# A change to a kernel

A Trainium2 kernel in raw Bass. Each change is traced through the code before it is run; then its result is given, and at the end why.

## The inputs

From the reference program:

~~~python
kernel_name = 'mk_adj_resnorm_d2_adj_64_b86e5b'
_drawn_inputs = setup_inputs
def setup_inputs(seed: int = 0):
    np.random.seed(seed)
    _w = jnp.asarray
    def _rec_inputs():
        import jax
        import jax.numpy as jnp
        _gk = jax.random.key(seed)
        x = -9.806e-05 + 1 * jax.random.normal(jax.random.fold_in(_gk, 1), (8192, 64), jnp.float32)
        _a = jax.random.bernoulli(jax.random.fold_in(_gk, 2), 0.00195312, (8192, 8192))
        adj = _a.astype(jnp.int32)
        return x, adj
    x, adj = _rec_inputs()
    def _L0_gnn_setup():
        import jax, jax.numpy as jnp
        import numpy as np
        ALPHA = 0.2
        NEG_BIG = -9000000000000000.0
        key = jax.random.key(seed)
        k1, k2, k3, k4, k5 = jax.random.split(key, 5)
        N, M, F_in, F_out = (8192, 8192, 64, 64)
        item_embs = jax.random.normal(k1, (N, F_in), dtype=jnp.float32)
        entity_embs = jax.random.normal(k2, (M, F_in), dtype=jnp.float32)
        adj = jax.random.randint(k3, (N, M), 0, 2, dtype=jnp.int32)
        W = jax.random.normal(k4, (F_in, F_out), dtype=jnp.float32)
        a = jax.random.normal(k5, (2 * F_out, 1), dtype=jnp.float32)
        return {'item_embs': item_embs, 'entity_embs': entity_embs, 'adj': adj, 'W': W, 'a': a}
    _L0_gnn_all = _L0_gnn_setup()
    _L0_gnn_in = {k: v for k, v in _L0_gnn_all.items() if k in ('entity_embs', 'W', 'a', )}
    del _L0_gnn_all
    def _L1_gnn_setup():
        import jax, jax.numpy as jnp
        import numpy as np
        N = 20000
        F = 64
        O = 64
        key = jax.random.key(seed)
        k1, k2, k3 = jax.random.split(key, 3)
        x = jax.random.normal(k1, (N, F), dtype=jnp.float32)
        adj = jax.random.randint(k2, (N, N), 0, 2, dtype=jnp.int32)
        stdv = float(np.sqrt(6.0 / (2 * F + O)))
        weight = jax.random.uniform(k3, (2 * F, O), dtype=jnp.float32, minval=-stdv, maxval=stdv)
        bias = jnp.zeros((O,), dtype=jnp.float32)
        return {'x': x, 'adj': adj, 'weight': weight, 'bias': bias}
    _L1_gnn_all = _L1_gnn_setup()
    _L1_gnn_in = {k: v for k, v in _L1_gnn_all.items() if k in ('weight', 'bias', )}
    del _L1_gnn_all
    return {
        "x": x,
        "adj": adj,
        "L0_gnn_entity_embs": _L0_gnn_in["entity_embs"],
        "L0_gnn_W": _L0_gnn_in["W"],
        "L0_gnn_a": _L0_gnn_in["a"],
        "L1_gnn_weight": _L1_gnn_in["weight"],
        "L1_gnn_bias": _L1_gnn_in["bias"],
    }
def setup_inputs(seed=0):
    import zlib
    import numpy as np
    out = dict(_drawn_inputs(seed))
    spreads = {'L1_gnn_bias': (0.0, 0.1)}
    factors = {}
    for name, (base, spread) in spreads.items():
        noise = np.random.default_rng([zlib.crc32(name.encode()), seed]).standard_normal(out[name].shape)
        drawn = base * np.exp(spread * noise) if base else spread * noise
        out[name] = jnp.asarray(drawn.astype(out[name].dtype))
    for name, factor in factors.items():
        out[name] = (out[name] * factor).astype(out[name].dtype)
    return out
~~~

## The kernel

This version passes the check below. Parts that the changes do not touch are left out, as marked.

~~~python
from contextlib import ExitStack
import concourse.bass as bass
from concourse import mybir
F32 = mybir.dt.float32
BF16 = mybir.dt.bfloat16
F16 = mybir.dt.float16
I16 = mybir.dt.int16
I32 = mybir.dt.int32
FP8 = mybir.dt.float8e4
ALU = mybir.AluOpType
ACT = mybir.ActivationFunctionType
AX = mybir.AxisListType
RMAX = bass.bass_isa.ReduceOp.max
P = 128
N = 8192
F = 64
TILES = N // P
IB = 1024
BLOCKS = N // IB
IT = IB // P
PAIR = 2
PAIRS = 4
OCT = PAIR * PAIRS
UNIT = 32
OPU = UNIT // OCT
OPB = TILES // OCT
OCTS = BLOCKS * OPB
RING = 6
PW = PAIR * IB
FE = F + 1
XW = 2 * F + 2
XU = 2 * F + 1
BIG = float(2 ** 17)
SLOPE = 0.2
REST = 1.0 - SLOPE
CODES = 32760.0
LO = 2048.0
EPS = 1e-5
FREE = 2
HALF = 512
def gnn_program(nc, x_t, adj_t, ent_t, w_t, a_col, wt1, bias1, out):
    s_row = nc.dram_tensor("s_row", (TILES, P), F32, kind="Internal").ap()
    edges = nc.dram_tensor("edges", (OCTS * PAIRS, P, PW // 2), I16, kind="Internal").ap()
    x16_d = nc.dram_tensor("x16_d", (BLOCKS, P, IT * XW), F16, kind="Internal").ap()
    x1_d = nc.dram_tensor("x1_d", (BLOCKS, P, IT * F), F32, kind="Internal").ap()
    ctx = ExitStack()
    with ctx:
        def sb(name, shape, dt):
            return ctx.enter_context(nc.sbuf_tensor(name, shape, dt))
        def sem(name):
            return ctx.enter_context(nc.semaphore(name))
        off = sb("off", [P, RING * OCT * IB], BF16)
# ... lines 53 to 56 left out
        prob = sb("prob", [P, 2, IB], F32)
        ent = sb("ent", [P, TILES, FE], F32)
        s_bc = sb("s_bc", [P, 2 * IB], F32)
        rows = sb("rows", [3, 2, IB], BF16)
# ... lines 61 to 63 left out
        t_hi = sb("t_hi", [P, TILES], F32)
        ident = sb("ident", [P, P], F32)
        ident16 = sb("ident16", [P, P], BF16)
        negbig = sb("negbig", [P, P], BF16)
        onesr = sb("onesr", [3, P], BF16)
# ... lines 69 to 73 left out
        mom = sb("mom", [P, 8, IT], F32)
# ... lines 75 to 79 left out
        maxes = sb("maxes", [P, 2, IT], F32)
        decay = sb("decay", [P, IT], F32)
        acc0 = sb("acc0", [P, IT, FE], F32)
        acc1 = sb("acc1", [P, IT, FE], F32)
        xblk = sb("xblk", [P, IT, F], F32)
        ya = sb("ya", [P, IT, F], F32)
        yb = sb("yb", [P, IT, F], F32)
# ... lines 87 to 93 left out
        e_all = off[:, 2 * TILES * F:4 * TILES * F].bitcast(F32).rearrange("p (t f) -> p t f", f=F)
        tmp = off[:, 4 * TILES * F:6 * TILES * F].bitcast(F32).rearrange("p (t f) -> p t f", f=F)
        EW = OCT * IB
        edge2 = off[:, 0:OPB * EW // 2].bitcast(FP8).rearrange("p (v n) -> p v n", v=OPB)
        x16_all = adjb[:, 0:3, :].rearrange("p a b -> p (a b)")[:, 0:TILES * XW // 2].bitcast(F16)\
            .rearrange("p (b t w) -> p b t w", b=BLOCKS, t=IT)
        bestf = cand[:, :].bitcast(F32)
        agg = ent[:, 0:18, :].rearrange("p a b -> p (a b)")[:, 0:9 * XU].rearrange("p (t w) -> p t w", t=9)
        nx = prob[:, 0, :].rearrange("p (t w) -> p t w", t=IT)
        nxT = prob[:, 1, :]
        ps = ctx.enter_context(nc.psum_tensor("ps", [P, 8, HALF], F32))
        score = [ps[:, 2 * n:2 * n + 2, :].rearrange("p a b -> p (a b)") for n in range(2)]
        sums = ps[:, 4:6, 0:4 * FE].rearrange("p a (t w) -> p a t w", t=4)
        sums_flat = ps[:, 4:6, 0:4 * FE]
        turn = ps[:, 6:8, :].rearrange("p a (t w) -> p (a t) w", w=P)
        turn16 = ps[0:3 * IT, 6, 0:HALF].bitcast(BF16)[:, 0:P]
        agg_ps = [ps[:, 3 * n:3 * n + 3, 0:3 * XU] for n in range(2)]
# ... lines 111 to 121 left out
        sbc_ld = sem("sbc_ld")
# ... lines 123 to 129 left out
        oct_done = sem("oct_done")
# ... lines 131 to 133 left out
        epi_a = sem("epi_a")
# ... lines 135 to 140 left out
        rows_ld = sem("rows_ld")
        rows_due = sem("rows_due")
        shift_in = sem("shift_in")
        decay_in = sem("decay_in")
        relu_in = sem("relu_in")
        score_in = sem("score_in")
        prob_in = sem("prob_in")
        sums_free = sem("sums_free")
        xblk_ld = sem("xblk_ld")
        elu_in = sem("elu_in")
        elu_out = sem("elu_out")
        var_in = sem("var_in")
# ... lines 153 to 155 left out
        x1_st = sem("x1_st")
        x1_free = sem("x1_free")
        e2_ld = [sem(f"e2_ld{v}") for v in range(OPB)]
        x2_ld = [sem(f"x2_ld{b}") for b in range(BLOCKS)]
        e2_used = sem("e2_used")
        agg_free = sem("agg_free")
        nx_ld = sem("nx_ld")
        nx_in = sem("nx_in")
        nx_x_in = sem("nx_x_in")
# ... lines 165 to 168 left out
        out_st = sem("out_st")
        block = ctx.enter_context(nc.Block())
        def whole(ap):
            return ap.rearrange("a p n -> (a p) n")
        def over_f(ap):
            return ap.unsqueeze(2).to_broadcast([P, IT, F])
        def over_t(ap):
            return ap.unsqueeze(1).to_broadcast([P, IT, F])
        def pair_of(o, k):
            return off[:, bass.ds((o % RING) * (OCT * IB) + k * PW, PW)]
        def edge_load(sp, b, v):
            sp.dma_start(edge2[:, v, :].bitcast(I16).rearrange("p (k n) -> p k n", k=PAIRS),
                         edges[bass.ds(b * (OPB * PAIRS) + v * PAIRS, PAIRS)]
                         .rearrange("k p n -> p k n")).then_inc(e2_ld[v], 16)
        @block.sync
        def _(sp):
            sp.dma_start(e_all, ent_t.rearrange("p (t f) -> p t f", f=F)).then_inc(ld_in, 16)
            sp.dma_start(w_s[:], w_t).then_inc(ld_in, 16)
            sp.dma_start(a_s[:], a_col).then_inc(ld_in, 16)
# ... lines 188 to 201 left out
            for k in range(PAIRS):
                sp.wait_ge(pair_done, (OCTS - 1) * PAIRS + k + 1)
                sp.dma_start(edges[(OCTS - 1) * PAIRS + k], edge[:, k, :].bitcast(I16)).then_inc(edge_st[k], 16)
            for b in range(BLOCKS):
                if b == BLOCKS - 1:
                    sp.wait_ge(oct_done, OCTS)
                    for k in range(PAIRS):
                        sp.wait_ge(edge_st[k], 16 * OCTS)
                    for v in range(OPB):
                        edge_load(sp, 0, v)
                sp.wait_ge(x16_st, 16 * (b + 1))
                sp.dma_start(x16_all[:, b], x16_d[b].rearrange("p (t w) -> p t w", t=IT)).then_inc(x2_ld[b], 16)
            with sp.Fori(1, BLOCKS) as b:
                for v in range(OPB):
                    sp.wait_ge(e2_used, (b - 1) * OPB + (v + 1))
                    edge_load(sp, b, v)
        @block.gpsimd
        def _(pool):
# ... lines 220 to 258 left out
            def block_of(b, more):
                load_rows(b, 0)
                if more:
                    pool.wait_ge(sbc_ld, b * 16 + 16)
                    pool.wait_ge(oct_done, b * OPB)
                    load_s(b + 1)
                load_rows(b, 1)
                finish_x1(b - 1)
                load_x(b)
            with pool.Fori(1, BLOCKS - 1) as b:
                block_of(b, True)
            block_of(BLOCKS - 1, False)
            finish_x1(BLOCKS - 1)
            pool.wait_ge(x1_st, 16 * BLOCKS)
            for b in range(BLOCKS):
                pool.wait_ge(var_in, BLOCKS + b + 1)
                pool.tensor_tensor(mom[:, 7, :], mom[:, 6, :], half[:, :], ALU.pow).then_inc(var_out, 1)
        @block.vector
        def _(dve):
            V = nc.vector
            at = [0]
            def link(ins, sem_, base=0):
                at[0] += 1
                ins.then_inc(sem_, 1)
                dve.wait_ge(sem_, base + at[0])
            V.memset(a_bc[:].rearrange("p a b -> p (a b)"), 1.0).then_inc(prep, 1)
            V.memset(onesr[:], 1.0).then_inc(prep, 1)
            V.memset(ones[:], 1.0).then_inc(prep, 1)
            V.memset(ent[:, :, F:FE], 1.0).then_inc(prep, 1)
            V.memset(x16[:, :, 2 * F:2 * F + 1], 1.0).then_inc(prep, 1)
            V.memset(x16[:, :, 2 * F + 1:XW], 0.0).then_inc(prep, 1)
            V.memset(sums_flat, 0.0).then_inc(sums_free, 1)
            at[0] = 6
            dve.wait_ge(pool_c, 3)
            V.tensor_scalar(negbig[:], ident[:], -BIG, None, ALU.mult).then_inc(prep, 1)
            V.tensor_copy(ident16[:], ident[:]).then_inc(prep, 1)
            at[0] = 8
            dve.wait_ge(prep, 8)
# ... lines 297 to 302 left out
            def over_tiles(ap):
                return ap.unsqueeze(1).to_broadcast([P, TILES, F])
# ... lines 305 to 323 left out
            link(V.tensor_scalar(t_hi[:], t_lo[:], REST, None, ALU.mult), prep)
            V.tensor_scalar(t_lo[:], t_lo[:], SLOPE, None, ALU.mult).then_inc(const_in, 1)
            dve.wait_ge(pe_prep, 3)
            link(V.tensor_scalar(mean_e[:], ps[:, 6, 2 * F:3 * F], 1.0 / N, None, ALU.mult), prep)
            def sweep_a(o, c, oo, ring_free=True, first=False):
                if ring_free:
                    dve.wait_ge(oct_done, o - (RING - 1))
                for k in range(PAIRS):
                    if not first:
                        dve.wait_ge(edge_st[k], o * 16)
                    dve.wait_ge(adj_ld[k], o * 16 + 16)
                    pair = pair_of(o, k)
                    V.tensor_scalar(pair, adjb[:, k, :], 0.0, None, ALU.is_le).then_inc(off_in, 1)
                    V.tensor_scalar(edge[:, k, :], adjb[:, k, :], 1.0, None, ALU.is_equal,
                                    saturate=False).then_inc(pair_done, 1)
                    dve.wait_ge(off_in, o * PAIRS + (k + 1))
                    if not first or k:
                        dve.wait_ge(best_up, o * PAIRS + k)
                    for n in range(PAIR):
                        tile_off = off[:, bass.ds((o % RING) * (OCT * IB) + (k * PAIR + n) * IB, IB)]
                        jt = (c * OPU + oo) * OCT + (k * PAIR + n)
                        V.tensor_scalar(cand[:, n * IB:(n + 1) * IB], tile_off, 0.0,
                                        code[:, bass.ds(jt, 1)], ALU.is_equal, ALU.mult).then_inc(cand_in, 1)
                    dve.wait_ge(cand_in, o * OCT + (k + 1) * PAIR)
                    V.tensor_tensor(best[:], best[:], cand[:], ALU.max).then_inc(best_up, 1)
            STATS = 8
            def stats(b, c):
                u = 2 * b + c
                at[0] = 0
                def step(ins):
                    link(ins, stat_step, u * STATS)
                dve.wait_ge(best_up, (u + 1) * (OPU * PAIRS))
                V.tensor_tensor(bestf, best[:, 0:IB], best[:, IB:PW], ALU.max).then_inc(best_in, 1)
                dve.wait_ge(best_T, u + 1)
                step(V.tensor_reduce(stat[:, 0, :], turn, AX.X, ALU.max))
                step(V.tensor_scalar(stat[:, 1, :], stat[:, 0, :], small[:, 5:6], small[:, 7:8],
                                     ALU.mult, ALU.add))
                s_b = s_col[:, bass.ds(b * IT, IT)]
                step(V.tensor_tensor(stat[:, 2, :], stat[:, 1, :], s_b, ALU.add))
                step(V.scalar_tensor_tensor(maxes[:, c, :], stat[:, 2, :], SLOPE, stat[:, 2, :],
                                            ALU.mult, ALU.max))
                step(V.scalar_tensor_tensor(stat[:, 3, :], s_b, SLOPE, maxes[:, c, :],
                                            ALU.mult, ALU.subtract))
                step(V.tensor_copy(parts[:, 0, :], stat[:, 3, :]))
                step(V.tensor_tensor(stat[:, 4, :], stat[:, 3, :], parts[:, 0, :], ALU.subtract))
                step(V.tensor_copy(parts[:, 1, :], stat[:, 4, :]))
                V.tensor_tensor(parts[:, 2, :], stat[:, 4, :], parts[:, 1, :], ALU.subtract).then_inc(parts_in, 1)
                if c == 1:
                    V.tensor_tensor(shift[:], maxes[:, 0, :], maxes[:, 1, :], ALU.subtract).then_inc(shift_in, 1)
                dve.wait_ge(parts_T, u + 1)
                if not (isinstance(u, int) and u == 0):
                    dve.wait_ge(rows_ld, u * 16)
                V.tensor_copy(partT[:, :], turn16).then_inc(partT_in, 1)
                assert at[0] == STATS
            def evac0(b):
                dve.wait_ge(oct_done, b * OPB + OPU)
                V.tensor_copy(acc0[:, :, :].rearrange("p (a t) w -> p a t w", a=2), sums).then_inc(epi_a, 1)
                dve.wait_ge(epi_a, b + 1)
                V.memset(sums_flat, 0.0).then_inc(sums_free, 1)
            EPI = 16
            def evac1(b, zero):
                at[0] = 0
                def step(ins):
                    link(ins, epi_step, b * EPI)
                dve.wait_ge(decay_in, b + 1)
                step(V.tensor_tensor(acc0[:, :, :], acc0[:, :, :],
                                     decay[:, :].unsqueeze(2).to_broadcast([P, IT, FE]), ALU.mult))
                dve.wait_ge(oct_done, b * OPB + OPB)
                step(V.tensor_tensor(acc1[:, :, :].rearrange("p (a t) w -> p a t w", a=2), sums,
                                     acc0[:, :, :].rearrange("p (a t) w -> p a t w", a=2), ALU.add))
                if zero:
                    V.memset(sums_flat, 0.0).then_inc(sums_free, 1)
                else:
                    for n in range(2):
                        dve.wait_ge(prob_in, BLOCKS * TILES + FREE)
                        V.memset(agg_ps[n], 0.0).then_inc(agg_free, 1)
                den = acc1[:, :, F:FE].rearrange("p t o -> p (t o)")
                step(V.tensor_scalar(mom[:, 0, :], den, 0.0, None, ALU.is_equal))
                step(V.tensor_tensor(mom[:, 1, :], den, mom[:, 0, :], ALU.add))
                step(V.reciprocal(mom[:, 2, :], mom[:, 1, :]))
                dve.wait_ge(x1_free, b + 1)
                step(V.tensor_tensor(ya[:], acc1[:, :, 0:F], over_f(mom[:, 2, :]), ALU.mult))
                step(V.tensor_tensor(yb[:], over_t(mean_e[:]), over_f(mom[:, 0, :]), ALU.mult))
                step(V.tensor_tensor(ya[:], ya[:], yb[:], ALU.add))
                dve.wait_ge(xblk_ld, b * 16 + 16)
                step(V.tensor_tensor(ya[:], ya[:], xblk[:], ALU.add))
                V.tensor_scalar(yb[:], ya[:], 0.0, None, ALU.min).then_inc(elu_in, 1)
            def norm(step, b):
                step(V.tensor_reduce(mom[:, 3, :], ya[:], AX.X, ALU.add))
# ... lines 413 to 418 left out
            def layer0_end(b):
                at[0] = 9
                def step(ins):
                    link(ins, epi_step, b * EPI)
                dve.wait_ge(elu_out, b + 1)
                step(V.scalar_tensor_tensor(ya[:], ya[:], 0.0, yb[:], ALU.max, ALU.add))
                step(V.scalar_tensor_tensor(ya[:], ya[:], -1.0, xblk[:], ALU.add, ALU.add))
                norm(step, b)
                V.tensor_tensor(ya[:], ya[:], over_f(mom[:, 7, :]), ALU.mult).then_inc(epi_b, 1)
                dve.wait_ge(epi_b, b * 3 + 1)
                V.tensor_copy(x16[:, :, 0:F], ya[:]).then_inc(epi_b, 1)
                dve.wait_ge(epi_b, b * 3 + 2)
                V.tensor_tensor(yb[:], ya[:], x16[:, :, 0:F], ALU.subtract).then_inc(epi_b, 1)
                dve.wait_ge(epi_b, b * 3 + 3)
                V.tensor_scalar(x16[:, :, F:2 * F], yb[:], LO, None, ALU.mult).then_inc(x16_in, 1)
                assert at[0] == EPI
            def clear_best(b):
                V.memset(best[:].bitcast(I32), 0).then_inc(best_clear, 1)
                dve.wait_ge(best_clear, b + 1)
# ... lines 438 to 442 left out
            for oo in range(OPU):
                sweep_a(OPU + oo, 1, oo, OPU + oo >= RING)
            stats(0, 1)
            def block_of(b):
                clear_best(b)
                sweep_a(b * OPB, 0, 0, True)
                evac0(b - 1)
                with dve.Fori(1, OPU) as oo:
                    sweep_a(b * OPB + oo, 0, oo, True)
                stats(b, 0)
                sweep_a(b * OPB + OPU, 1, 0, True)
                evac1(b - 1, True)
                with dve.Fori(1, OPU) as oo:
                    sweep_a(b * OPB + OPU + oo, 1, oo, True)
                stats(b, 1)
                layer0_end(b - 1)
            with dve.Fori(1, BLOCKS) as b:
                block_of(b)
            last = BLOCKS - 1
            evac0(last)
            evac1(last, False)
            layer0_end(last)
            FIN = 10
            def layer1_end(b, n, more):
                at[0] = 0
                def step(ins):
                    link(ins, fin_step, b * FIN)
                dve.wait_ge(e2_used, (b + 1) * OPB)
                step(V.tensor_copy(agg.rearrange("p (a t) w -> p a (t w)", a=3), agg_ps[n]))
                if more:
                    V.memset(agg_ps[n], 0.0).then_inc(agg_free, 1)
                step(V.reciprocal(mom[:, 0, :], agg[:, 0:IT, 2 * F:XU].rearrange("p t o -> p (t o)")))
                if b == 0:
                    dve.wait_ge(x1_st, 16 * BLOCKS)
                else:
                    dve.wait_ge(out_st, b * 16)
                step(V.scalar_tensor_tensor(ya[:], agg[:, 0:IT, F:2 * F], 1.0 / LO, agg[:, 0:IT, 0:F],
                                            ALU.mult, ALU.add))
                V.tensor_tensor(nx[:, :, 0:F], ya[:], over_f(mom[:, 0, :]), ALU.mult).then_inc(nx_in, 1)
                dve.wait_ge(y_ps, b + 1)
                step(V.tensor_tensor(ya[:], ps[:, 6, :].rearrange("p (t f) -> p t f", f=F), xblk[:], ALU.add))
                step(V.tensor_tensor(ya[:], ya[:], over_t(bias_s[:]), ALU.add))
                norm(step, b + BLOCKS)
                V.tensor_tensor(ya[:], ya[:], over_f(mom[:, 7, :]), ALU.mult).then_inc(out_in, 1)
                assert at[0] == FIN
            dve.wait_ge(ld_w, 32)
            for b in range(BLOCKS):
                layer1_end(b, b % 2, b + 2 < BLOCKS)
        @block.scalar
        def _(act):
            A = nc.scalar
            def octet(b, c, oo):
                o = b * OPB + (c * OPU + oo)
                srow = s_bc[:, bass.ds((b % 2) * IB, IB)]
                def relu(t):
                    jt = (c * OPU + oo) * OCT + t
                    act.wait_ge(prob_in, o * OCT + (t + 1))
                    A.activation(score[t % 2], srow, ACT.Relu, scale=REST,
                                 bias=t_hi[:, bass.ds(jt, 1)]).then_inc(relu_in, 1)
                relu(0)
                for t in range(OCT):
                    if t + 1 < OCT:
                        relu(t + 1)
                    jt = (c * OPU + oo) * OCT + t
                    act.wait_ge(score_in, o * OCT + (t + 1))
                    A.activation(prob[:, t % 2, :], score[t % 2], ACT.Exp,
                                 bias=t_lo[:, bass.ds(jt, 1)]).then_inc(prob_in, 1)
            def exp_decay(b):
                act.wait_ge(shift_in, b + 1)
                A.activation(decay[:], shift[:], ACT.Exp).then_inc(decay_in, 1)
            def exp_elu(b):
                act.wait_ge(elu_in, b + 1)
                A.activation(yb[:], yb[:], ACT.Exp).then_inc(elu_out, 1)
            def block_of(b, elu):
                act.wait_ge(sbc_ld, b * 16 + 16)
                with act.Fori(0, OPU // 2) as oo:
                    octet(b, 0, oo)
                if elu:
                    exp_elu(b - 1)
                with act.Fori(OPU // 2, OPU) as oo:
                    octet(b, 0, oo)
                exp_decay(b)
                with act.Fori(0, OPU) as oo:
                    octet(b, 1, oo)
            act.sem_inc(prob_in, FREE)
            act.wait_ge(const_in, 3)
            act.wait_ge(pe_prep, 4)
            block_of(0, False)
            with act.Fori(1, BLOCKS) as b:
                block_of(b, True)
            exp_elu(BLOCKS - 1)
            act.wait_ge(x1_st, 16 * BLOCKS)
            for b in range(BLOCKS):
                if b:
                    act.wait_ge(out_in, b)
                    act.dma_start(out[b - 1], ya[:].rearrange("p t f -> p (t f)")).then_inc(out_st, 16)
                act.dma_start(xblk[:].rearrange("p t f -> p (t f)"), x1_d[b]).then_inc(nx_ld, 16)
                act.wait_ge(nx_ld, 16 * (b + 1))
                A.copy(nx[:, :, F:2 * F], xblk[:]).then_inc(nx_x_in, 1)
                act.wait_ge(nx_T, b + 1)
                A.copy(nxT, turn.rearrange("p t w -> p (t w)")).then_inc(nxT_in, 1)
            act.wait_ge(out_in, BLOCKS)
            act.dma_start(out[BLOCKS - 1], ya[:].rearrange("p t f -> p (t f)")).then_inc(out_st, 16)
            act.wait_ge(out_st, 16 * BLOCKS)
        @block.tensor
        def _(pe):
            M = nc.tensor.matmul
# ... lines 550 to 564 left out
            def turn_best(u):
                pe.wait_ge(best_in, u + 1)
                for t in range(IT):
                    ins = nc.tensor.transpose(turn[:, t, :], bestf[:, t * P:(t + 1) * P], ident[:, :])
                ins.then_inc(best_T, 1)
            def turn_parts(u):
                pe.wait_ge(parts_in, u + 1)
                nc.tensor.transpose(turn16, parts[:, :, :].rearrange("p k t -> p (k t)"),
                                    ident16[:, :]).then_inc(parts_T, 1)
            def octet(b, c, oo, then):
                o = b * OPB + (c * OPU + oo)
                def add(t):
                    if t == 0:
                        pe.wait_ge(rows_ld, (2 * b + c) * 16 + 16)
                    pe.wait_ge(relu_in, o * OCT + (t + 1))
                    for h in range(2):
                        M(score[t % 2][:, h * HALF:(h + 1) * HALF], negbig[:, :],
                          off[:, bass.ds((o % RING) * (OCT * IB) + t * IB + h * HALF, HALF)],
                          start=False, stop=True, skip_group_check=True)
                    for h in range(2):
                        ins = M(score[t % 2][:, h * HALF:(h + 1) * HALF], onesr[:, :],
                                rows[:, c, h * HALF:(h + 1) * HALF], start=False, stop=True,
                                skip_group_check=True)
                    ins.then_inc(score_in, 1)
                def weigh(t):
                    if t == 0:
                        pe.wait_ge(sums_free, 2 * b + c + 1)
                    pe.wait_ge(prob_in, o * OCT + (t + 1 + FREE))
                    jt = (c * OPU + oo) * OCT + t
                    for n in range(IT):
                        ins = M(sums[:, n // 4, n % 4, :], prob[:, t % 2, n * P:(n + 1) * P],
                                ent[:, bass.ds(jt, 1), :].rearrange("p a w -> p (a w)"),
                                start=False, stop=True, skip_group_check=True)
                    if t == OCT - 1:
                        ins.then_inc(oct_done, 1)
                add(0)
                for t in range(OCT):
                    if t + 1 < OCT:
                        add(t + 1)
                    weigh(t)
                    if t in then:
                        then[t]()
            def unit(b, c, more):
                u = 2 * b + c
                with pe.Fori(0, OPU - 1) as oo:
                    octet(b, c, oo, {})
                octet(b, c, OPU - 1, {1: lambda: turn_best(u + 1), 4: lambda: turn_parts(u + 1)} if more else {})
            turn_best(0)
            turn_parts(0)
            with pe.Fori(0, BLOCKS - 1) as b:
                unit(b, 0, True)
                unit(b, 1, True)
            unit(BLOCKS - 1, 0, True)
            unit(BLOCKS - 1, 1, False)
            def edges_of(b, n, then):
                pe.wait_ge(agg_free, b + 1)
                for v in range(OPB):
                    pe.wait_ge(e2_ld[v], b * 16 + 16)
                    pe.wait_ge(x2_ld[v], 16)
                    for t in range(OCT):
                        for m in range(IT):
                            ins = M(agg_ps[n][:, m // 3, (m % 3) * XU:(m % 3 + 1) * XU],
                                    edge2[:, v, t * IB + m * P:t * IB + (m + 1) * P],
                                    x16_all[:, v, t, 0:XU], start=False, stop=True, skip_group_check=True)
                    ins.then_inc(e2_used, 1)
                    if v in then:
                        then[v]()
            def turn_nx(b):
                pe.wait_ge(nx_in, b + 1)
                pe.wait_ge(nx_x_in, b + 1)
                for m in range(IT):
                    ins = nc.tensor.transpose(turn[:, m, :], nx[:, m, :], ident[:, :])
                ins.then_inc(nx_T, 1)
            def apply_weight(b):
                pe.wait_ge(nxT_in, b + 1)
                for m in range(IT):
                    ins = M(ps[:, 6, m * F:(m + 1) * F], nxT[:, m * P:(m + 1) * P], wt_s[:, :],
                            start=True, stop=True)
                ins.then_inc(y_ps, 1)
            edges_of(0, 0, {})
            for b in range(1, BLOCKS):
                edges_of(b, b % 2, {3: lambda: turn_nx(b - 1), 5: lambda: apply_weight(b - 1)})
            turn_nx(BLOCKS - 1)
            apply_weight(BLOCKS - 1)
def kernel(x, adj, L0_gnn_entity_embs, L0_gnn_W, L0_gnn_a, L1_gnn_weight, L1_gnn_bias):
# ... lines 650 to 652 left out
    def tiled(a):
        return np.ascontiguousarray(np.asarray(a).reshape(TILES, P, F).transpose(1, 0, 2)).reshape(P, TILES * F)
# ... lines 655 to 665 left out
    args = [nc.dram_tensor(k, a.shape, mybir.dt.from_np(a.dtype), kind="ExternalInput").ap()
            for k, a in arrays.items()]
    out = nc.dram_tensor("out", (BLOCKS, P, IT * F), F32, kind="ExternalOutput").ap()
# ... lines 669 to 672 left out
~~~

## The check

Each version is built for the chip and then run in the instruction-level simulator with its race detector on. The run must end, and the outputs must be finite and agree with the reference within bounds. A version can fail by a data race, a semaphore race, a deadlock, NaN or inf, wrong values, a read of memory that it has not written, or a refusal by the build. The simulator fills memory that was never written with NaN and refuses most reads of bytes that still belong to an earlier tile.

## Change 1, to the kernel above

~~~diff
--- before.py
+++ after.py
@@ -80,7 +80,7 @@
         maxes = sb("maxes", [P, 2, IT], F32)
         decay = sb("decay", [P, IT], F32)
         acc0 = sb("acc0", [P, IT, FE], F32)
-        acc1 = sb("acc1", [P, IT, FE], F32)
+        accT = sb("accT", [FE, IB], F32)
         xblk = sb("xblk", [P, IT, F], F32)
         ya = sb("ya", [P, IT, F], F32)
         yb = sb("yb", [P, IT, F], F32)
@@ -94,7 +94,9 @@
         e_all = off[:, 2 * TILES * F:4 * TILES * F].bitcast(F32).rearrange("p (t f) -> p t f", f=F)
         tmp = off[:, 4 * TILES * F:6 * TILES * F].bitcast(F32).rearrange("p (t f) -> p t f", f=F)
         EW = OCT * IB
-        edge2 = off[:, 0:OPB * EW // 2].bitcast(FP8).rearrange("p (v n) -> p v n", v=OPB)
+        slot2 = [(OCTS - RING + v // 2) % RING for v in range(OPB)]
+        edge2 = [off[:, slot2[v] * EW + v % 2 * (EW // 2):slot2[v] * EW + (v % 2 + 1) * (EW // 2)].bitcast(FP8)
+                 for v in range(OPB)]
         x16_all = adjb[:, 0:3, :].rearrange("p a b -> p (a b)")[:, 0:TILES * XW // 2].bitcast(F16)\
             .rearrange("p (b t w) -> p b t w", b=BLOCKS, t=IT)
         bestf = cand[:, :].bitcast(F32)
@@ -103,8 +105,7 @@
         nxT = prob[:, 1, :]
         ps = ctx.enter_context(nc.psum_tensor("ps", [P, 8, HALF], F32))
         score = [ps[:, 2 * n:2 * n + 2, :].rearrange("p a b -> p (a b)") for n in range(2)]
-        sums = ps[:, 4:6, 0:4 * FE].rearrange("p a (t w) -> p a t w", t=4)
-        sums_flat = ps[:, 4:6, 0:4 * FE]
+        sums = ps[0:FE, 4:6, :].rearrange("p a b -> p (a b)")
         turn = ps[:, 6:8, :].rearrange("p a (t w) -> p (a t) w", w=P)
         turn16 = ps[0:3 * IT, 6, 0:HALF].bitcast(BF16)[:, 0:P]
         agg_ps = [ps[:, 3 * n:3 * n + 3, 0:3 * XU] for n in range(2)]
@@ -143,9 +144,11 @@
         shift_in = sem("shift_in")
         decay_in = sem("decay_in")
         relu_in = sem("relu_in")
+        relu_due = sem("relu_due")
         score_in = sem("score_in")
         prob_in = sem("prob_in")
-        sums_free = sem("sums_free")
+        acc_in = sem("acc_in")
+        acc_T = sem("acc_T")
         xblk_ld = sem("xblk_ld")
         elu_in = sem("elu_in")
         elu_out = sem("elu_out")
@@ -158,6 +161,7 @@
         e2_ld = [sem(f"e2_ld{v}") for v in range(OPB)]
         x2_ld = [sem(f"x2_ld{b}") for b in range(BLOCKS)]
         e2_used = sem("e2_used")
+        e2_seen = sem("e2_seen")
         agg_free = sem("agg_free")
         nx_ld = sem("nx_ld")
         nx_in = sem("nx_in")
@@ -177,7 +181,7 @@
         def pair_of(o, k):
             return off[:, bass.ds((o % RING) * (OCT * IB) + k * PW, PW)]
         def edge_load(sp, b, v):
-            sp.dma_start(edge2[:, v, :].bitcast(I16).rearrange("p (k n) -> p k n", k=PAIRS),
+            sp.dma_start(edge2[v].bitcast(I16).rearrange("p (k n) -> p k n", k=PAIRS),
                          edges[bass.ds(b * (OPB * PAIRS) + v * PAIRS, PAIRS)]
                          .rearrange("k p n -> p k n")).then_inc(e2_ld[v], 16)
         @block.sync
@@ -204,10 +208,10 @@
                 sp.dma_start(edges[(OCTS - 1) * PAIRS + k], edge[:, k, :].bitcast(I16)).then_inc(edge_st[k], 16)
             for b in range(BLOCKS):
                 if b == BLOCKS - 1:
-                    sp.wait_ge(oct_done, OCTS)
                     for k in range(PAIRS):
                         sp.wait_ge(edge_st[k], 16 * OCTS)
                     for v in range(OPB):
+                        sp.wait_ge(oct_done, OCTS - RING + v // 2 + 1)
                         edge_load(sp, 0, v)
                 sp.wait_ge(x16_st, 16 * (b + 1))
                 sp.dma_start(x16_all[:, b], x16_d[b].rearrange("p (t w) -> p t w", t=IT)).then_inc(x2_ld[b], 16)
@@ -270,8 +274,8 @@
             block_of(BLOCKS - 1, False)
             finish_x1(BLOCKS - 1)
             pool.wait_ge(x1_st, 16 * BLOCKS)
-            for b in range(BLOCKS):
-                pool.wait_ge(var_in, BLOCKS + b + 1)
+            with pool.Fori(0, BLOCKS) as b:
+                pool.wait_ge(var_in, b + (BLOCKS + 1))
                 pool.tensor_tensor(mom[:, 7, :], mom[:, 6, :], half[:, :], ALU.pow).then_inc(var_out, 1)
         @block.vector
         def _(dve):
@@ -287,7 +291,6 @@
             V.memset(ent[:, :, F:FE], 1.0).then_inc(prep, 1)
             V.memset(x16[:, :, 2 * F:2 * F + 1], 1.0).then_inc(prep, 1)
             V.memset(x16[:, :, 2 * F + 1:XW], 0.0).then_inc(prep, 1)
-            V.memset(sums_flat, 0.0).then_inc(sums_free, 1)
             at[0] = 6
             dve.wait_ge(pool_c, 3)
             V.tensor_scalar(negbig[:], ident[:], -BIG, None, ALU.mult).then_inc(prep, 1)
@@ -326,9 +329,9 @@
             dve.wait_ge(pe_prep, 3)
             link(V.tensor_scalar(mean_e[:], ps[:, 6, 2 * F:3 * F], 1.0 / N, None, ALU.mult), prep)
             def sweep_a(o, c, oo, ring_free=True, first=False):
-                if ring_free:
-                    dve.wait_ge(oct_done, o - (RING - 1))
                 for k in range(PAIRS):
+                    if ring_free:
+                        dve.wait_ge(score_in, (o - RING) * OCT + (k + 1) * PAIR)
                     if not first:
                         dve.wait_ge(edge_st[k], o * 16)
                     dve.wait_ge(adj_ld[k], o * 16 + 16)
@@ -376,33 +379,25 @@
                 V.tensor_copy(partT[:, :], turn16).then_inc(partT_in, 1)
                 assert at[0] == STATS
             def evac0(b):
-                dve.wait_ge(oct_done, b * OPB + OPU)
-                V.tensor_copy(acc0[:, :, :].rearrange("p (a t) w -> p a t w", a=2), sums).then_inc(epi_a, 1)
-                dve.wait_ge(epi_a, b + 1)
-                V.memset(sums_flat, 0.0).then_inc(sums_free, 1)
+                dve.wait_ge(acc_T, 2 * b + 1)
+                V.tensor_copy(acc0[:, :, :], turn[:, :, 0:FE]).then_inc(epi_a, 1)
             EPI = 16
-            def evac1(b, zero):
+            def evac1(b):
                 at[0] = 0
                 def step(ins):
                     link(ins, epi_step, b * EPI)
+                dve.wait_ge(epi_a, b + 1)
                 dve.wait_ge(decay_in, b + 1)
                 step(V.tensor_tensor(acc0[:, :, :], acc0[:, :, :],
                                      decay[:, :].unsqueeze(2).to_broadcast([P, IT, FE]), ALU.mult))
-                dve.wait_ge(oct_done, b * OPB + OPB)
-                step(V.tensor_tensor(acc1[:, :, :].rearrange("p (a t) w -> p a t w", a=2), sums,
-                                     acc0[:, :, :].rearrange("p (a t) w -> p a t w", a=2), ALU.add))
-                if zero:
-                    V.memset(sums_flat, 0.0).then_inc(sums_free, 1)
-                else:
-                    for n in range(2):
-                        dve.wait_ge(prob_in, BLOCKS * TILES + FREE)
-                        V.memset(agg_ps[n], 0.0).then_inc(agg_free, 1)
-                den = acc1[:, :, F:FE].rearrange("p t o -> p (t o)")
+                dve.wait_ge(acc_T, 2 * b + 2)
+                step(V.tensor_tensor(acc0[:, :, :], turn[:, :, 0:FE], acc0[:, :, :], ALU.add))
+                den = acc0[:, :, F:FE].rearrange("p t o -> p (t o)")
                 step(V.tensor_scalar(mom[:, 0, :], den, 0.0, None, ALU.is_equal))
                 step(V.tensor_tensor(mom[:, 1, :], den, mom[:, 0, :], ALU.add))
                 step(V.reciprocal(mom[:, 2, :], mom[:, 1, :]))
                 dve.wait_ge(x1_free, b + 1)
-                step(V.tensor_tensor(ya[:], acc1[:, :, 0:F], over_f(mom[:, 2, :]), ALU.mult))
+                step(V.tensor_tensor(ya[:], acc0[:, :, 0:F], over_f(mom[:, 2, :]), ALU.mult))
                 step(V.tensor_tensor(yb[:], over_t(mean_e[:]), over_f(mom[:, 0, :]), ALU.mult))
                 step(V.tensor_tensor(ya[:], ya[:], yb[:], ALU.add))
                 dve.wait_ge(xblk_ld, b * 16 + 16)
@@ -443,36 +438,43 @@
             for oo in range(OPU):
                 sweep_a(OPU + oo, 1, oo, OPU + oo >= RING)
             stats(0, 1)
+            clear_best(1)
             def block_of(b):
-                clear_best(b)
-                sweep_a(b * OPB, 0, 0, True)
+                with dve.Fori(0, 2) as oo:
+                    sweep_a(b * OPB + oo, 0, oo, True)
                 evac0(b - 1)
-                with dve.Fori(1, OPU) as oo:
+                with dve.Fori(2, OPU) as oo:
                     sweep_a(b * OPB + oo, 0, oo, True)
+                dve.wait_ge(epi_a, b)
                 stats(b, 0)
-                sweep_a(b * OPB + OPU, 1, 0, True)
-                evac1(b - 1, True)
-                with dve.Fori(1, OPU) as oo:
+                with dve.Fori(0, 2) as oo:
+                    sweep_a(b * OPB + OPU + oo, 1, oo, True)
+                evac1(b - 1)
+                with dve.Fori(2, OPU) as oo:
                     sweep_a(b * OPB + OPU + oo, 1, oo, True)
                 stats(b, 1)
+                clear_best(b + 1)
                 layer0_end(b - 1)
             with dve.Fori(1, BLOCKS) as b:
                 block_of(b)
             last = BLOCKS - 1
             evac0(last)
-            evac1(last, False)
+            dve.wait_ge(prob_in, BLOCKS * TILES + FREE)
+            V.memset(agg_ps[0], 0.0).then_inc(agg_free, 1)
+            dve.wait_ge(acc_in, 2 * BLOCKS)
+            V.memset(agg_ps[1], 0.0).then_inc(agg_free, 1)
+            evac1(last)
             layer0_end(last)
             FIN = 10
-            def layer1_end(b, n, more):
+            def layer1_end(b, n, first=False):
                 at[0] = 0
                 def step(ins):
                     link(ins, fin_step, b * FIN)
                 dve.wait_ge(e2_used, (b + 1) * OPB)
                 step(V.tensor_copy(agg.rearrange("p (a t) w -> p a (t w)", a=3), agg_ps[n]))
-                if more:
-                    V.memset(agg_ps[n], 0.0).then_inc(agg_free, 1)
+                V.memset(agg_ps[n], 0.0).then_inc(agg_free, 1)
                 step(V.reciprocal(mom[:, 0, :], agg[:, 0:IT, 2 * F:XU].rearrange("p t o -> p (t o)")))
-                if b == 0:
+                if first:
                     dve.wait_ge(x1_st, 16 * BLOCKS)
                 else:
                     dve.wait_ge(out_st, b * 16)
@@ -486,61 +488,89 @@
                 V.tensor_tensor(ya[:], ya[:], over_f(mom[:, 7, :]), ALU.mult).then_inc(out_in, 1)
                 assert at[0] == FIN
             dve.wait_ge(ld_w, 32)
-            for b in range(BLOCKS):
-                layer1_end(b, b % 2, b + 2 < BLOCKS)
+            layer1_end(0, 0, True)
+            layer1_end(1, 1)
+            with dve.Fori(1, BLOCKS // 2) as two:
+                for n in range(2):
+                    layer1_end(two * 2 + n, n)
         @block.scalar
         def _(act):
             A = nc.scalar
-            def octet(b, c, oo):
-                o = b * OPB + (c * OPU + oo)
-                srow = s_bc[:, bass.ds((b % 2) * IB, IB)]
-                def relu(t):
+            def relu(b, c, oo, t):
+                act.wait_ge(prob_in, (b * OPB + (c * OPU + oo)) * OCT + (t + 1))
+                if isinstance(oo, int):
+                    act.sem_inc(relu_due, 1)
+                jt = (c * OPU + oo) * OCT + t
+                A.activation(score[t % 2], s_bc[:, bass.ds((b % 2) * IB, IB)], ACT.Relu, scale=REST,
+                             bias=t_hi[:, bass.ds(jt, 1)]).then_inc(relu_in, 1)
+            def octet(b, c, oo, after, then):
+                for t in range(OCT):
+                    act.wait_ge(score_in, (b * OPB + (c * OPU + oo)) * OCT + (t + 1))
                     jt = (c * OPU + oo) * OCT + t
-                    act.wait_ge(prob_in, o * OCT + (t + 1))
-                    A.activation(score[t % 2], srow, ACT.Relu, scale=REST,
-                                 bias=t_hi[:, bass.ds(jt, 1)]).then_inc(relu_in, 1)
-                relu(0)
-                for t in range(OCT):
-                    if t + 1 < OCT:
-                        relu(t + 1)
-                    jt = (c * OPU + oo) * OCT + t
-                    act.wait_ge(score_in, o * OCT + (t + 1))
                     A.activation(prob[:, t % 2, :], score[t % 2], ACT.Exp,
                                  bias=t_lo[:, bass.ds(jt, 1)]).then_inc(prob_in, 1)
+                    if t in then:
+                        then[t]()
+                    if t + 2 < OCT:
+                        relu(b, c, oo, t + 2)
+                    elif after:
+                        if t + 2 == OCT and after[1] == 0 and c == 1:
+                            act.wait_ge(sbc_ld, after[0] * 16 + 16)
+                        relu(*after, t + 2 - OCT)
+            def evac(u):
+                act.wait_ge(oct_done, u * OPU + OPU)
+                if not (isinstance(u, int) and u == 0):
+                    act.wait_ge(acc_T, u)
+                A.copy(accT[:, :], sums).then_inc(acc_in, 1)
             def exp_decay(b):
                 act.wait_ge(shift_in, b + 1)
                 A.activation(decay[:], shift[:], ACT.Exp).then_inc(decay_in, 1)
             def exp_elu(b):
                 act.wait_ge(elu_in, b + 1)
                 A.activation(yb[:], yb[:], ACT.Exp).then_inc(elu_out, 1)
-            def block_of(b, elu):
-                act.wait_ge(sbc_ld, b * 16 + 16)
-                with act.Fori(0, OPU // 2) as oo:
-                    octet(b, 0, oo)
-                if elu:
-                    exp_elu(b - 1)
-                with act.Fori(OPU // 2, OPU) as oo:
-                    octet(b, 0, oo)
-                exp_decay(b)
-                with act.Fori(0, OPU) as oo:
-                    octet(b, 1, oo)
+            def unit(b, c, after):
+                u = 2 * b + c
+                if isinstance(u, int) and u == 0:
+                    octet(b, c, 0, (b, c, 1), {})
+                else:
+                    octet(b, c, 0, (b, c, 1), {0: lambda: evac(u - 1)})
+                with act.Fori(1, OPU - 1) as oo:
+                    octet(b, c, oo, (b, c, oo + 1), {})
+                if c == 1:
+                    octet(b, c, OPU - 1, after, {0: lambda: exp_decay(b)})
+                elif isinstance(b, int) and b == 0:
+                    octet(b, c, OPU - 1, after, {})
+                else:
+                    octet(b, c, OPU - 1, after, {0: lambda: exp_elu(b - 1)})
             act.sem_inc(prob_in, FREE)
             act.wait_ge(const_in, 3)
             act.wait_ge(pe_prep, 4)
-            block_of(0, False)
-            with act.Fori(1, BLOCKS) as b:
-                block_of(b, True)
-            exp_elu(BLOCKS - 1)
-            act.wait_ge(x1_st, 16 * BLOCKS)
-            for b in range(BLOCKS):
-                if b:
+            act.wait_ge(sbc_ld, 16)
+            last = BLOCKS - 1
+            relu(0, 0, 0, 0)
+            relu(0, 0, 0, 1)
+            unit(0, 0, (0, 1, 0))
+            with act.Fori(0, last) as b:
+                unit(b, 1, (b + 1, 0, 0))
+                unit(b + 1, 0, (b + 1, 1, 0))
+            unit(last, 1, None)
+            evac(2 * last + 1)
+            exp_elu(last)
+            def layer1(b, first=False):
+                if not first:
                     act.wait_ge(out_in, b)
-                    act.dma_start(out[b - 1], ya[:].rearrange("p t f -> p (t f)")).then_inc(out_st, 16)
-                act.dma_start(xblk[:].rearrange("p t f -> p (t f)"), x1_d[b]).then_inc(nx_ld, 16)
-                act.wait_ge(nx_ld, 16 * (b + 1))
+                    act.dma_start(whole(out[bass.ds(b - 1, 1)]), ya[:].rearrange("p t f -> p (t f)"))\
+                        .then_inc(out_st, 16)
+                act.dma_start(xblk[:].rearrange("p t f -> p (t f)"), whole(x1_d[bass.ds(b, 1)]))\
+                    .then_inc(nx_ld, 16)
+                act.wait_ge(nx_ld, b * 16 + 16)
                 A.copy(nx[:, :, F:2 * F], xblk[:]).then_inc(nx_x_in, 1)
                 act.wait_ge(nx_T, b + 1)
                 A.copy(nxT, turn.rearrange("p t w -> p (t w)")).then_inc(nxT_in, 1)
+            act.wait_ge(x1_st, 16 * BLOCKS)
+            layer1(0, True)
+            with act.Fori(1, BLOCKS) as b:
+                layer1(b)
             act.wait_ge(out_in, BLOCKS)
             act.dma_start(out[BLOCKS - 1], ya[:].rearrange("p t f -> p (t f)")).then_inc(out_st, 16)
             act.wait_ge(out_st, 16 * BLOCKS)
@@ -571,60 +601,78 @@
                 pe.wait_ge(parts_in, u + 1)
                 nc.tensor.transpose(turn16, parts[:, :, :].rearrange("p k t -> p (k t)"),
                                     ident16[:, :]).then_inc(parts_T, 1)
-            def octet(b, c, oo, then):
+            def turn_sums(u):
+                pe.wait_ge(acc_in, u + 1)
+                for t in range(IT):
+                    ins = nc.tensor.transpose(turn[:, t, 0:FE], accT[:, t * P:(t + 1) * P], ident[0:FE, 0:FE])
+                ins.then_inc(acc_T, 1)
+            def add(b, c, oo, t):
                 o = b * OPB + (c * OPU + oo)
-                def add(t):
-                    if t == 0:
-                        pe.wait_ge(rows_ld, (2 * b + c) * 16 + 16)
-                    pe.wait_ge(relu_in, o * OCT + (t + 1))
-                    for h in range(2):
-                        M(score[t % 2][:, h * HALF:(h + 1) * HALF], negbig[:, :],
-                          off[:, bass.ds((o % RING) * (OCT * IB) + t * IB + h * HALF, HALF)],
-                          start=False, stop=True, skip_group_check=True)
-                    for h in range(2):
-                        ins = M(score[t % 2][:, h * HALF:(h + 1) * HALF], onesr[:, :],
-                                rows[:, c, h * HALF:(h + 1) * HALF], start=False, stop=True,
-                                skip_group_check=True)
-                    ins.then_inc(score_in, 1)
-                def weigh(t):
-                    if t == 0:
-                        pe.wait_ge(sums_free, 2 * b + c + 1)
+                pe.wait_ge(relu_in, o * OCT + (t + 1))
+                for h in range(2):
+                    M(score[t % 2][:, h * HALF:(h + 1) * HALF], negbig[:, :],
+                      off[:, bass.ds((o % RING) * (OCT * IB) + t * IB + h * HALF, HALF)],
+                      start=False, stop=True, skip_group_check=True)
+                for h in range(2):
+                    ins = M(score[t % 2][:, h * HALF:(h + 1) * HALF], onesr[:, :],
+                            rows[:, c, h * HALF:(h + 1) * HALF], start=False, stop=True,
+                            skip_group_check=True)
+                ins.then_inc(score_in, 1)
+            def octet(b, c, oo, after, then, fresh=False):
+                o = b * OPB + (c * OPU + oo)
+                for t in range(OCT):
+                    if t + 1 < OCT:
+                        add(b, c, oo, t + 1)
+                    elif after:
+                        if oo is last_oo:
+                            pe.wait_ge(rows_ld, (2 * b + c) * 16 + 32)
+                        add(*after, 0)
+                    if fresh and t == 0 and not (isinstance(b, int) and 2 * b + c == 0):
+                        pe.wait_ge(acc_in, 2 * b + c)
                     pe.wait_ge(prob_in, o * OCT + (t + 1 + FREE))
                     jt = (c * OPU + oo) * OCT + t
-                    for n in range(IT):
-                        ins = M(sums[:, n // 4, n % 4, :], prob[:, t % 2, n * P:(n + 1) * P],
-                                ent[:, bass.ds(jt, 1), :].rearrange("p a w -> p (a w)"),
-                                start=False, stop=True, skip_group_check=True)
+                    for h in range(2):
+                        ins = M(sums[:, h * HALF:(h + 1) * HALF],
+                                ent[:, jt, :], prob[:, t % 2, h * HALF:(h + 1) * HALF],
+                                start=fresh and t == 0, stop=True, skip_group_check=True)
                     if t == OCT - 1:
                         ins.then_inc(oct_done, 1)
-                add(0)
-                for t in range(OCT):
-                    if t + 1 < OCT:
-                        add(t + 1)
-                    weigh(t)
                     if t in then:
                         then[t]()
-            def unit(b, c, more):
+            last_oo = OPU - 1
+            def unit(b, c, after):
                 u = 2 * b + c
-                with pe.Fori(0, OPU - 1) as oo:
-                    octet(b, c, oo, {})
-                octet(b, c, OPU - 1, {1: lambda: turn_best(u + 1), 4: lambda: turn_parts(u + 1)} if more else {})
+                first = isinstance(u, int) and u == 0
+                octet(b, c, 0, (b, c, 1), {} if first else {3: lambda: turn_sums(u - 1)}, fresh=True)
+                for oo in range(1, OPU - 1):
+                    octet(b, c, oo, (b, c, oo + 1), {})
+                octet(b, c, last_oo, after, {0: lambda: turn_best(u + 1), 4: lambda: turn_parts(u + 1)} if after else {})
             turn_best(0)
             turn_parts(0)
-            with pe.Fori(0, BLOCKS - 1) as b:
-                unit(b, 0, True)
-                unit(b, 1, True)
-            unit(BLOCKS - 1, 0, True)
-            unit(BLOCKS - 1, 1, False)
-            def edges_of(b, n, then):
+            last = BLOCKS - 1
+            for n in range(12):
+                M(turn[:, 4:8, :].rearrange("p t w -> p (t w)"), negbig[:, :], off[:, 0:HALF],
+                  start=True, stop=True, skip_group_check=True)
+            pe.wait_ge(rows_ld, 16)
+            add(0, 0, 0, 0)
+            unit(0, 0, (0, 1, 0))
+            with pe.Fori(0, last) as b:
+                unit(b, 1, (b + 1, 0, 0))
+                unit(b + 1, 0, (b + 1, 1, 0))
+            unit(last, 1, None)
+            pe.wait_ge(epi_a, BLOCKS)
+            turn_sums(2 * last + 1)
+            def edges_of(b, n, then, first=False):
                 pe.wait_ge(agg_free, b + 1)
                 for v in range(OPB):
                     pe.wait_ge(e2_ld[v], b * 16 + 16)
-                    pe.wait_ge(x2_ld[v], 16)
+                    pe.sem_inc(e2_seen, 1)
+                    if first:
+                        pe.wait_ge(x2_ld[v], 16)
                     for t in range(OCT):
                         for m in range(IT):
                             ins = M(agg_ps[n][:, m // 3, (m % 3) * XU:(m % 3 + 1) * XU],
-                                    edge2[:, v, t * IB + m * P:t * IB + (m + 1) * P],
+                                    edge2[v][:, t * IB + m * P:t * IB + (m + 1) * P],
                                     x16_all[:, v, t, 0:XU], start=False, stop=True, skip_group_check=True)
                     ins.then_inc(e2_used, 1)
                     if v in then:
@@ -641,9 +689,13 @@
                     ins = M(ps[:, 6, m * F:(m + 1) * F], nxT[:, m * P:(m + 1) * P], wt_s[:, :],
                             start=True, stop=True)
                 ins.then_inc(y_ps, 1)
-            edges_of(0, 0, {})
-            for b in range(1, BLOCKS):
-                edges_of(b, b % 2, {3: lambda: turn_nx(b - 1), 5: lambda: apply_weight(b - 1)})
+            def behind(b):
+                return {3: lambda: turn_nx(b), 5: lambda: apply_weight(b)}
+            edges_of(0, 0, {}, True)
+            with pe.Fori(0, BLOCKS // 2 - 1) as two:
+                edges_of(two * 2 + 1, 1, behind(two * 2))
+                edges_of(two * 2 + 2, 0, behind(two * 2 + 1))
+            edges_of(BLOCKS - 1, 1, behind(BLOCKS - 2))
             turn_nx(BLOCKS - 1)
             apply_weight(BLOCKS - 1)
 def kernel(x, adj, L0_gnn_entity_embs, L0_gnn_W, L0_gnn_a, L1_gnn_weight, L1_gnn_bias):
~~~

### Trace

1. Hunks in order.
- `acc1` goes and `accT` [65, 1024] F32 arrives.
- `edge2` becomes a list over ring slots of `off`.
- `sums` becomes `ps[0:FE, 4:6, :]`, banks 4 and 5.
- `relu_due`, `acc_in`, `acc_T`, `e2_seen` are added; `sums_free` goes.
- `edge_load` indexes `edge2[v]`, and sync waits per slot on `oct_done`.
- The last gpsimd loop becomes a `Fori`.
- The first `sums_flat` memset goes.
- `sweep_a` waits per pair on `score_in`.
- `evac0`/`evac1` read `turn` (banks 6, 7).
- DVE block order, `clear_best`, the `agg_ps` memsets and `layer1_end` change.
- Scalar pipelines `relu` across octets and gains `evac`.
- PE gains `turn_sums`, cross-octet `add`, transposed weighing, 12 extra matmuls, and rolled layer-1 loops.

2. Space. `accT` costs 4096 bytes per partition against 2080 for `acc1`, so growth is 2016 bytes. Several allocations are left out, so no total can be formed.

3. `edge2`. `slot2` is (58 + v//2) % 6: 4,4,5,5,0,0,1,1. Each half slot is 4096 BF16 columns, that is 8192 FP8 or 4096 I16, and 4 by 1024 I16 matches PW//2. Could a later octet still use a slot? Octets 58..63 hold slots 4,5,0,1,2,3. `sp.wait_ge(oct_done, OCTS - RING + v // 2 + 1)` asks 59..62, the completion of octets 58..61, the final owners. Edge stores are awaited first. Closed.

4. Ring reuse. Pair k of octet o overwrites tiles 2k and 2k+1 of octet o-6. The wait is `(o - RING) * OCT + (k + 1) * PAIR`: for o=6, k=0 it is 2; for o=63, k=3 it is 464. `score_in` rises on the last matmul of each `add`, and the TensorE page of the Trainium skill says matmuls start and complete in program order, so both mask reads are over. DVE's own `off` reads are closed by `best_up`.

5. Score banks. `relu` of tile T waits for `prob_in` T+1; with FREE = 2 that means T-1 exps, covering the exp of T-2 on the same `score` half. First trips: T=0 waits 1, T=1 waits 2, both met by `act.sem_inc(prob_in, FREE)`. `add` waits `relu_in` T+1. The written bits of banks 0 to 3 are set in lines left out, and no new `start=True` touches those banks before layer 1.

6. `prob`. Exp T overwrites the half read by weigh T-2. PE order is add(T) after weigh(T-2), also across octets: add(after, 0) follows weigh 6 and precedes weigh 7. Exp T waits `score_in` T+1, so the read is complete.

7. Weighing. The operands are `ent[:, jt, :]` [128, 65] and `prob` [128, 512], output [65, 512]: one bank each for h=0 and h=1. `jt` is a Python integer on PE, since `oo` is. With `start=fresh and t == 0` each bank is cleared once per unit over quadrants 0 to 2, and all 32 tiles write the same columns. Is `sums` still being read? PE waits `acc_in` 2b+c before the fresh write; `evac(u-1)` waits `oct_done` 4u. For unit 0 nothing precedes; the passing version already held zeros in 260 columns of these banks from the start.

8. Does that pair lock up? At the end of unit u-1, PE needs the next tile 0's relu, issued by scalar after exp 6. PE then weighs tile 7 and raises `oct_done`. In unit u PE needs relu 1, issued after exp 7, then blocks on `acc_in`. Scalar does exp 0, whose score is done, then `evac`. It proceeds.

9. `accT` and `turn`. `evac(u)` waits `acc_T` u, so `turn_sums(u-1)` has read `accT`. The transpose [65,128] with `ident[0:FE, 0:FE]` gives [128, 65]. Is `turn` free when `turn_sums(u-1)` runs in unit u? `turn_best(u)` was reduced before `parts_in`; the `turn16` copy leads to the rows load of unit u. `load_rows` is left out. Before `turn_best` of the following unit, `best_in` must rise: DVE does `dve.wait_ge(epi_a, b)` before `stats(b, 0)`, and the read in `evac1` is linked before `stats(b, 1)`. At the end `pe.wait_ge(epi_a, BLOCKS)` guards `turn_sums(15)`. `evac0(b)` waits 2b+1 and `evac1(b)` 2b+2: right counts.

10. DVE progress. In block b, `evac0(b-1)` needs `turn_sums(2b-2)`, in unit (b-1, 1), octet 0. The two sweeps before it need octets 8b-6 and 8b-5, from unit (b-1, 0). `evac1(b-1)` needs `turn_sums(2b-1)`, in unit (b, 0); its two preceding sweeps need octets 8b-2 and 8b-1. Scalar waits in `exp_elu(b-1)` at octet 3 of (b, 0), after exp 0; nothing before `evac1(b-1)` depends on that octet. `turn_best(u+1)` at octet 3 needs sweeps up to 4u+7, hence scores of octet 4u+1. No cycle.

11. `epi_step` counts: `evac1` has 9 linked steps, matching `at[0] = 9`. `clear_best` runs for 1, then b+1 to 8, its wait b+1 matching one increment each if the left-out lines hold `clear_best(0)`, as the old block start at b=1 implies. `prep` remains 6 after the removed memset, which raised only `sums_free`.

12. `s_bc`. Early relu of block b+1 follows `act.wait_ge(sbc_ld, after[0] * 16 + 16)` at t=6. `load_s(b+2)` needs `oct_done` (b+1)*8, which needs exp 7, later on scalar: neither data nor count is overtaken. Rows: the first PE wait is 16; later `(2 * b + c) * 16 + 32` at octet 3, where `oo is last_oo` compares the same small integer 3.

13. The 12 matmuls write `turn[:, 4:8]`, bank 7, and read `off[:, 0:HALF]`. Written? `best_in` 1 follows sweeps 0 to 3. Overwritten meanwhile? Octet 6 waits `score_in` 2, behind these matmuls. DVE's reduce of `turn` precedes `parts_in`, which PE has awaited, and the `turn16` copy is in bank 6. No collision.

14. `relu_due` and `e2_seen` have no waiter in the printed lines; they cannot block.

15. Layer 1 clears. `agg_ps[0]` (banks 0-2) is cleared after all 512 exps; `agg_ps[1]` (3-5) after `acc_in` 16. Quadrant 3 of banks 4, 5 may have unset bits: overwrite or add onto zero agree, as the PSUM page of the Trainium skill states for a zero seed. `agg_free` reaches 2, then b+3; `edges_of(b)` wants b+1. The extra memsets for b=6, 7 touch 0-2 while PE uses 3-5 or 6-7, then 3-5 while PE uses 6-7.

16. Rolled loops: `edges_of` runs 0; 1..6 in pairs; 7, with parity kept. `layer1_end` runs 0, 1, then 2..7. `out_st` b*16 and `nx_ld` b*16+16 match. `x2_ld` is needed once. `nx` in `prob` is written after `evac(15)`, hence after all weighing. `nx`, `nxT` and `xblk` reuse is closed by `y_ps`, `out_in` and `nx_T`. `norm` is partly left out but already took a loop index.

17. Weighing: no fault found. The riskiest access is the fresh write into `sums` beside scalar's read, closed by `pe.wait_ge(acc_in, 2 * b + c)`; next is `turn`, closed by the `epi_a` waits. The forecast is a pass, with residual doubt over left-out row loads.

Verdict before the run: it passes the check (chance of passing: 84 in 100).

### Result

The version passed the check.

## Why change 1 passed

A near version failed with a data race:

~~~text
PsumBankConflict: PSUM bank conflict (core 0): PE WRITE(ps) and the earlier DVE READ(ps) both use PSUM bank 6, partitions 0-31, and nothing orders them: the earlier instruction is DVE instruction #1666 and engine PE is only synchronized with DVE instructions through #1652.
Prior Instruction I-1836 : DVE TensorCopy wait:S[acc_T]>=15 out=[dt.float32@acc0_set:[[520, 128], [1, 520]]] in=[dt.float32@ps_set+3072:[[4096, 128], [128, 8], [1, 65]]]  update:S[epi_a]++1
[cut]
~~~

From that version to this one:

~~~diff
--- before.py
+++ after.py
@@ -661,4 +661,5 @@
                 unit(b + 1, 0, (b + 1, 1, 0))
             unit(last, 1, None)
+            pe.wait_ge(epi_a, BLOCKS)
             turn_sums(2 * last + 1)
             def edges_of(b, n, then, first=False):
~~~

The likeliest break was `turn` (banks 6 and 7). `turn_sums(14)` fills it and DVE copies it out in `evac0(7)`, the `[acc_T]>=15` TensorCopy of the message, whose input offset 3072 is 6 × 512 floats, bank 6. `turn_sums(15)` then rewrites it. Its own `pe.wait_ge(acc_in, u + 1)` proves only that scalar filled `accT`: scalar waited on `acc_T`, PE's own increment, not on DVE's read.

Earlier rewrites are ordered through `best_in`. `dve.wait_ge(epi_a, b)` precedes `stats(b, 0)`, `evac1(b - 1)` is linked before `stats(b, 1)`, and PE passes `turn_best` before the next `turn_sums`. The last unit is `unit(last, 1, None)`, so no `turn_best` follows `evac0(7)`. `pe.wait_ge(epi_a, BLOCKS)` closes exactly that: `epi_a` reaches 8 when the eighth `evac0` ends.

Without that line the near version failed in bank 6, PE being synchronized with DVE through #1652 and the read being #1666. The part of the message shown prints no PE instruction; the write is `turn_sums(15)`, since the rest of `unit(last, 1, None)` writes only banks 0 to 5, and the added line stands directly before it.

The rule that two engines on one bank and quadrant must be ordered comes from the message and the PSUM page of the Trainium skill. The orderings named above rest on printed waits.

On a chip. No chip run of this version is shown, and a pass in the simulator leaves that open.

The trace in hindsight. The forecast was right. Step 9 decided it: it carried the `turn` reads through `epi_a` and `best_in` and named the final guard, the very line the near version lacks. Step 17 ranked the fresh write into `sums` above `turn`; both are closed, by the waits that it names and, for the earlier rewrites of `turn`, by `best_in`. Steps 9 and 12 rested partly on `load_rows` and `load_s`, step 5 on unseen preparation of the written bits, step 11 on an unprinted `clear_best(0)`, step 16 on `norm`. The pass settles those doubts for the simulator, as well as the space total left open in step 2.

To carry over. When a PSUM area is refilled by PE and emptied by another engine, and the ordering comes indirectly through a later step of the loop, check the last trip, where that step is dropped, for a wait of its own on the reader's increment.
